# A change to a kernel

A Trainium2 kernel in raw Bass. Each change is traced through the code before it is run; then its result is given, and at the end why.

## The inputs

The reference program's inputs, by name, type and shape:

~~~text
x: float32 [8, 128, 256]
ctx_2048: float32 [8, 128, 256]
mask_Bx1x2048_bf1: bool [8, 1, 256]
mask_BxS2_ik0: int32 [8, 128]
mask_BxS2_bf1: bool [8, 128]
L0_xattn_Wq: float32 [128, 128]
L0_xattn_bq: float32 [128]
L0_xattn_Wk: float32 [128, 128]
L0_xattn_bk: float32 [128]
L0_xattn_Wv: float32 [128, 128]
L0_xattn_bv: float32 [128]
L1_xattn_q_w: float32 [256, 256]
L1_xattn_q_b: float32 [256]
L1_xattn_kv_w: float32 [256, 512]
L1_xattn_kv_b: float32 [512]
L1_xattn_out_w: float32 [256, 256]
L1_xattn_out_b: float32 [256]
L1_xattn_postnorm_w: float32 [256]
L1_xattn_mlp_w1: float32 [256, 1024]
L1_xattn_mlp_b1: float32 [1024]
L1_xattn_mlp_w2: float32 [1024, 256]
L1_xattn_mlp_b2: float32 [256]
L2_xattn_ln1_scale: float32 [256]
L2_xattn_ln1_offset: float32 [256]
L2_xattn_wq1: float32 [256, 2048]
L2_xattn_bq1: float32 [2048]
L2_xattn_wk1: float32 [256, 2048]
L2_xattn_bk1: float32 [2048]
L2_xattn_wv1: float32 [256, 2048]
L2_xattn_bv1: float32 [2048]
L2_xattn_wo1: float32 [2048, 256]
L2_xattn_bo1: float32 [256]
L2_xattn_bias_k1: float32 [1, 1, 16, 128]
L2_xattn_bias_v1: float32 [1, 1, 16, 128]
L2_xattn_ln2_scale: float32 [256]
L2_xattn_ln2_offset: float32 [256]
L2_xattn_wq2: float32 [256, 2048]
L2_xattn_bq2: float32 [2048]
L2_xattn_wk2: float32 [256, 2048]
L2_xattn_bk2: float32 [2048]
L2_xattn_wv2: float32 [256, 2048]
L2_xattn_bv2: float32 [2048]
L2_xattn_wo2: float32 [2048, 256]
L2_xattn_bo2: float32 [256]
L2_xattn_bias_k2: float32 [1, 1, 16, 128]
L2_xattn_bias_v2: float32 [1, 1, 16, 128]
L2_xattn_ln_mlp_scale: float32 [256]
L2_xattn_ln_mlp_offset: float32 [256]
L2_xattn_w_fc1: float32 [256, 1024]
L2_xattn_b_fc1: float32 [1024]
L2_xattn_w_fc2: float32 [1024, 256]
L2_xattn_b_fc2: float32 [256]
L3_xattn_ln1_w: float32 [256]
L3_xattn_ln1_b: float32 [256]
L3_xattn_q_w: float32 [256, 256]
L3_xattn_q_b: float32 [256]
L3_xattn_k_w: float32 [256, 256]
L3_xattn_k_b: float32 [256]
L3_xattn_v_w: float32 [256, 256]
L3_xattn_v_b: float32 [256]
L3_xattn_cproj_w: float32 [256, 256]
L3_xattn_cproj_b: float32 [256]
L3_xattn_ln2_w: float32 [256]
L3_xattn_ln2_b: float32 [256]
L3_xattn_fc_w: float32 [256, 1024]
L3_xattn_fc_b: float32 [1024]
L3_xattn_proj_w: float32 [1024, 256]
L3_xattn_proj_b: float32 [256]
~~~

## The kernel

This version passes the check below. Parts that the changes do not touch are left out, as marked.

~~~python
from contextlib import ExitStack
import numpy as np
import concourse.bass as bass
from concourse import mybir
F32 = mybir.dt.float32
F32R = mybir.dt.float32r
U8 = mybir.dt.uint8
I32 = mybir.dt.int32
ACT = mybir.ActivationFunctionType
ALU = mybir.AluOpType
AX = mybir.AxisListType
P = 128
B = 8
D = 256
KT = D // P
H = 16
DK2 = 128
PAIRS = H // 2
FF = 4 * D
FT = FF // P
PACK = 1024
MASKED = -float(2 ** 100)
Q0_SCALE = 8 ** -0.5
Q2_SCALE = DK2 ** -0.5
PACKS = ["L0w0"]
for _n in (["L0sel", "L1att", "L1sel", "L1w1_", "L1w2_", "L3sel"] + [f"L2p{i}_" for i in range(2 * PAIRS)]
           + ["L2w1_", "L2w2_", "L3att", "L3w1_", "L3w2_"]):
    PACKS += [_n + "0", _n + "1"]
PACK_AT = {n: i for i, n in enumerate(PACKS)}
PARTS = 4
HI_AT = {}
for _n in PACKS:
    if not _n.startswith(("L0w", "L0sel", "L1sel", "L3sel")):
        HI_AT[_n] = PARTS * sum(PACK_AT[m] % 2 == PACK_AT[_n] % 2 for m in HI_AT)
COLS = {}
for _n, _w in ([("ones0", 1), ("ones1", 1), ("L0q", 1), ("L0k", 1), ("L1q", 2), ("L1k", 2), ("L1w", 2), ("L1b1", 8)]
               + [(f"L2{s}{l}", w) for l in (1, 2) for s, w in (("q", 16), ("k", 16), ("bk", 16), ("bv", 16), ("lw", 2), ("lb", 2))]
               + [("L2mw", 2), ("L2mb", 2), ("L2b1", 8), ("L3q", 2), ("L3k", 2), ("L3lw", 2), ("L3lb", 2),
                  ("L3mw", 2), ("L3mb", 2), ("L3b1", 8)]):
    COLS[_n] = (sum(w for _, w in COLS.values()), _w)
NCOLS = sum(w for _, w in COLS.values())
ROWS = ["L0v", "L1v", "L1o", "L1b2", "L2bo1", "L2bo2", "L2b2", "L3v", "L3o", "L3b2"]
ROW_SET = 5
ATT = {
    "L0": dict(iters=8, keys=256, units=2, key_tiles=2, stack_a=2, stack_d=1),
    "L1": dict(iters=4, keys=256, units=2, key_tiles=2, stack_a=3, stack_d=2),
    "L3": dict(iters=4, keys=128, units=1, key_tiles=1, stack_a=2, stack_d=1),
}
STEPS = 4
T_LAG = 3
NORMS = ["ctx", "lat", "L1r", "L2n1", "L2n2", "L2nm", "L3n1", "L3nm"]
def att_order(ph):
    c = ATT[ph]
    U = c["units"]
    per_step = 2 * U
    per_it = STEPS * per_step
    total = c["iters"] * per_it
    prep = {"L0": [(1, "pq", 0)], "L1": [(0, "pq", 0), (1, "pk", 0), (2, "pk", 1)], "L3": [(0, "pq", 0), (0, "pk", 0)]}[ph]
    dense = {"L0": [(2 * 4 + 2, "dq", 0), (3 * 4 + 0, "dv", 0)],
             "L1": [(2 * 4 + 1, "dq", 0), (2 * 4 + 2, "dk", 0), (2 * 4 + 3, "dk", 1), (3 * 4 + 3, "dv", 0), (4 * 4 + 3, "dv", 1)],
             "L3": [(2 * 2 + 1, "dq", 0), (2 * 2 + 1, "dk", 0), (3 * 2 + 1, "dv", 0)]}[ph]
    weights = {"L0": {40: ["L1att0"], 48: ["L1att1"]}, "L1": {total + 1: ["L1w1_0"], total + 2: ["L1w1_1"]},
               "L3": {total + 1: ["L3w1_0"], total + 2: ["L3w1_1"]}}[ph]
    for _, e, k in dense:
        yield (e, 0, k)
    for _, e, k in prep:
        yield (e, 0, k)
    for u in range(total + T_LAG + 2):
        s, r = divmod(u, per_step)
        if u < total:
            yield ("S", u)
        if 0 <= u - T_LAG < total:
            yield ("T", u - T_LAG)
        if u < total:
            for at, e, k in prep:
                if r == at and s + 1 < c["iters"] * STEPS:
                    yield (e, s + 1, k)
            for at, e, k in dense:
                it, o = divmod(u - at, per_it)
                if o == 0 and it >= 0 and it + 1 < c["iters"]:
                    yield (e, it + 1, k)
        for name in weights.get(u, ()):
            yield ("w", name)
        w = u - T_LAG - 1
        if w >= 0 and w < total and w % U == U - 1:
            yield ("PV", w // U)
            if w % per_it >= per_it - 2 * U + U - 1:
                yield ("OUT", w // U // (2 * STEPS), w // U % 2)
        if w >= 1 and w % per_it == 0:
            yield ("WO", w // per_it - 1)
def late(order, kinds):
    order = list(order)
    scores = [n for n, e in enumerate(order) if e[0] == "S"]
    kept = []
    for n, e in enumerate(order):
        if e[0] in kinds and scores[0] < n < scores[-1]:
            kept.append(e)
            continue
        yield e
        if e[0] == "S":
            yield from kept
            kept = []
def wide_order():
    pairs = 2 * PAIRS
    def start(p):
        for hd in range(2):
            for ch in range(2):
                yield ("k", p, hd, ch)
        for k in range(4):
            yield ("v", p, k)
        yield ("norm", p // PAIRS)
        for hd in range(2):
            for ch in range(2):
                yield ("q", p, hd, ch)
    yield from start(0)
    for p in range(pairs):
        last = p % PAIRS == PAIRS - 1
        first = p % PAIRS == 0
        for u in range(12 if last else 8):
            g = 8 * p + u
            if u < 8:
                yield ("S", g)
            if 0 <= u - 1 < 8 or u == 0 and not first:
                yield ("T", g - 1)
            if u < 8:
                yield ("R", g)
            if u < 4 and not first:
                yield ("WO", p - 1, u)
            if u >= 8:
                yield ("WO", p, u - 8)
            if not last and u >= 4:
                yield ("v", p + 1, u - 4)
            if u < 10 and (u >= 2 or not first):
                yield ("PV", g - 2)
            if not last and u < 8:
                yield ("qk"[u // 2 % 2], p + 1, u // 4, u % 2)
            if u < 2 and p > 0:
                yield ("w", f"L2p{p}_1", 2 + u, 1)
            if u in (2, 3) and p + 1 < pairs:
                yield ("w", f"L2p{p + 1}_1", u - 2, 1)
            if 4 <= u < 8 and p + 2 < pairs:
                yield ("w", f"L2p{p + 2}_0", u - 4, 1)
            if 4 <= u < 8 and p == pairs - 1:
                yield ("w", f"L2w1_{u // 6}", 2 * (u % 2), 2)
        if last and not p == pairs - 1:
            yield from start(p + 1)
QK_AT = {}
for _n, _e in enumerate(e for e in wide_order() if e[0] in ("q", "k")):
    QK_AT[_e] = _n + 1
def mlp_order(name):
    for c in range(B // 2):
        for f2 in range(FT // 2):
            yield ("up", c, f2)
            if c == 0 and f2 in (0, 1):
                yield ("w", f"{name}w2_{f2}", 0, PARTS)
            if name == "L1" and c == 1 and f2 in (0, 2):
                yield ("w", f"L3sel{f2 // 2}", 0, PARTS)
        if c == B // 2 - 1:
            if name == "L1":
                yield ("w", "L2p0_0", 0, PARTS)
                yield ("w", "L2p0_1", 0, 2)
                yield ("w", "L2p0_1", 2, 2)
            if name == "L2":
                yield ("w", "L3att0", 0, PARTS)
                yield ("w", "L3att1", 0, PARTS)
        yield ("down", c)
def build(nc, x, ctx_in, mask_t, mask_s2, mask_s3, packs, cols, rows, l2rows, inds, ident_in, out):
    stack = ExitStack()
    with stack:
        def sb(name, shape, dt=F32):
            return stack.enter_context(nc.sbuf_tensor(name, shape, dt))
        def sem(name):
            return stack.enter_context(nc.semaphore(name))
        ps = stack.enter_context(nc.psum_tensor("ps", [P, 8, 512], F32))
        S_BANK, T_BANK, O_BANK, J_BANK = 0, 2, 4, 6
        X = sb("X", [P, B, D])
        XH = sb("XH", [P, B, D])
        wraw = sb("wraw", [P, 2, PACK])
        ident = sb("ident", [P, P])
        col = sb("col", [P, NCOLS])
        row = sb("row", [P, ROW_SET, D])
        prob = sb("prob", [P, 3, 512])
        probT = sb("probT", [P, 3, 512])
        nmax = sb("nmax", [P, 4, 4])
        psums = sb("psums", [P, 4, 4])
        prec = sb("prec", [P, 4, 4])
        st6 = sb("st6", [P, B, 6])
        mv = sb("mv", [P, B, 2])
        sd = sb("sd", [P, 6, B])
        eps = sb("eps", [P, 2])
        q0b = sb("q0b", [P, 1])
        l2q = sb("l2q", [P, 2, H])
        bvr = sb("bvr", [P, 2, 2, D])
        ct = [sb(f"ct{i}", [P, KT, B, P], F32R) for i in range(2)]
        ht = [sb(f"ht{i}", [P, KT, B, P], F32R) for i in range(2)]
        sel = sb("sel", [P, 16, P], F32R)
        indr = sb("indr", [1, 2, P], F32R)
        mb13 = sb("mb13", [1, B * P], F32R)
        mt8 = sb("mt8", [P, B, D], U8)
        mraw3 = sb("mraw3", [1, B * P], U8)
        fs = sb("fs", [P, 10264])
        rs = sb("rs", [P, 13312], F32R)
        def carve(t, at, shape):
            n = int(np.prod(shape))
            names = "abcdef"[:len(shape)]
            kw = {c: k for c, k in zip(names[1:], shape[1:])}
            v = t[:, at:at + n]
            if len(shape) > 1:
                v = v.rearrange(f"p ({' '.join(names)}) -> p {' '.join(names)}", **kw)
            return v, at + n
        def carve2(t, at, shape):
            h, at = carve(t, at, shape)
            l, at = carve(t, at, shape)
            return [h, l], at
        A0, A1, A2 = 0, 4096, 8192
        ksA, _ = carve(rs, A0, [2, 2048])
        ksB, _ = carve(rs, A1, [2, 2048])
        awA, _ = carve2(rs, A1, [4, KT, D])
        awB, _ = carve2(rs, A0, [4, KT, D])
        ks = {"L0": ksA, "L1": ksA, "L3": ksB}
        aw = {"L1": awA, "L3": awB}
        qs, o = carve(rs, A2, [2, 512])
        dq, o = carve2(rs, o, [2, D])
        dk, o = carve2(rs, o, [2, 512])
        uu, o = carve2(rs, o, [2, 2, P])
        assert o <= 13312
        mb0 = ht[1][0:1].rearrange("p f b n -> p (f b n)")
        vt, o = carve(fs, 0, [2, 2, 2, H, 32])
        ms, o = carve(fs, o, [2, B, D])
        xq, o = carve(fs, o, [D])
        w0, o = carve(fs, o, [3, P])
        msq, o = carve(fs, o, [D])
        assert o <= 10264
        pw = [carve2(rs, A0, [4, 512])[0], carve2(rs, A1, [4, 512])[0]]
        cc, o = carve2(rs, A2, [2, B, P])
        assert o <= 13312
        qT, o = carve(fs, 0, [3, B, P])
        kT, o = carve(fs, o, [3, B, P + 1])
        v2, o = carve(fs, o, [2, B, 2, P])
        assert o <= 10264
        mw1 = {m: carve2(rs, A1 if m == "L3" else A0, [KT, FF])[0] for m in ("L1", "L2", "L3")}
        mw2 = {m: carve2(rs, A0 if m == "L3" else A1, [FT, D])[0] for m in ("L1", "L2", "L3")}
        gg, o = carve2(rs, A2, [FT, D])
        assert o <= 13312
        gf, _ = carve(fs, 0, [2, 512])
        c_in, x_in = sem("constants_loaded"), sem("x_and_ctx_loaded")
        rowb_in = sem("second_rows_loaded")
        l_in = [sem(f"pack_loaded{i}") for i in range(2)]
        bv_in = [sem(f"l2_rows_loaded{i}") for i in range(2)]
        w_hi = [sem(f"weight_hi_written{i}") for i in range(2)]
        w_lo = [sem(f"weight_pack_taken{i}") for i in range(2)]
        w_v = sem("l2_v_weights_split")
        jm = sem("general_bank_filled")
        a_setup, g_setup = sem("scalar_setup"), sem("off_diagonal_zeroed")
        eps_ok = sem("eps_set")
        vzero = sem("values_zeroed")
        l0stat, l0sq, l0n = sem("l0_stats"), sem("l0_sqrt"), sem("l0_norm_factors")
        l0mul, g_link = sem("l0_x_times_deviation"), sem("pool_chain")
        xn_done = sem("l0_x_normalised")
        l0var, l0dev, fin = sem("l0_variance"), sem("l0_deviation"), sem("l0_result")
        ybias = sem("residual_biased")
        dch = sem("vector_chain")
        out_done = sem("output_written")
        A = {ph: {n: sem(f"{ph}_{n}") for n in ["hi", "dense", "stA", "stD", "vals", "sm", "mx", "ex", "rc", "nm", "tm", "teA", "teD",
                                                "pm", "oeA", "mask"] + (["xq"] if ph == "L0" else ["oeD", "done"])} for ph in ATT}
        L = {n: sem(f"L2_{n}") for n in ("qk", "v", "bv", "sm", "mx", "ex", "rc", "nm", "tm", "teA", "teD", "pm", "ch", "cl", "acc")}
        M = {m: {n: sem(f"{m}_{n}") for n in ("gelu", "lo", "out")} for m in ("L1m", "L2m", "L3m")}
        N = {n: {k: sem(f"{n}_{k}") for k in (["hi", "lo"] if n in ("ctx", "lat") else ["stat", "sq", "r", "xh", "xp", "a", "lo"])}
             for n in NORMS}
        block = stack.enter_context(nc.Block())
        def C(name, i=0):
            return col[:, COLS[name][0] + i:COLS[name][0] + i + 1]
        def R(name):
            return row[:, ROWS.index(name) % ROW_SET, :]
        def taken(eng, name):
            n = PACK_AT[name]
            eng.wait_ge(w_lo[n % 2], n // 2 + 1)
        def loaded(eng, name):
            n = PACK_AT[name]
            eng.wait_ge(l_in[n % 2], 16 * (n // 2 + 1))
        def pack_dst(name, part, parts):
            half = int(name[-1])
            base = name[:-1]
            at = half * PACK + part * (PACK // PARTS)
            cut = slice(at, at + parts * (PACK // PARTS))
            if base == "L0w":
                return [w0.rearrange("p a b -> p (a b)")]
            if base.endswith("sel"):
                return [sel[:, :, :].rearrange("p a b -> p (a b)")[:, cut]]
            if base.endswith("att"):
# ... lines 291 to 322 left out
        def _(pe):
            filled = [0]
            freed_by = [[], []]
            def j_bank():
                i = filled[0] % 2
                for s, v in freed_by[i]:
                    pe.wait_ge(s, v)
                return ps[:, J_BANK + i, :]
            def j_full(last, *frees):
                last.then_inc(jm, 1)
                freed_by[filled[0] % 2] = frees
                filled[0] += 1
            def three(dst, w, m, start, stop):
                nc.tensor.matmul(dst, w[0], m[1], start=start, stop=False)
                nc.tensor.matmul(dst, w[1], m[0], start=False, stop=False)
                return nc.tensor.matmul(dst, w[0], m[0], start=False, stop=stop)
            def both(f):
                return [f(0), f(1)]
# ... lines 341 to 355 left out
            def dense(ph, e, it, k, a):
                if ph == "L0":
                    if it == 0 and e == "dq":
                        taken(pe, "L0w0")
                    bank = j_bank()
                    if e == "dq":
                        nc.tensor.matmul(bank[:, 0:D], w0[:, 0, :], X[:, it, :], start=True, stop=True)
                        j_full(nc.tensor.matmul(bank[:, D:2 * D], w0[:, 1, :], XH[:, it, :], start=True, stop=True), (a["dense"], it + 1))
                        return
                    for t in range(2):
                        last = nc.tensor.matmul(bank[:, t * P:(t + 1) * P], XH[:, it, t * P:(t + 1) * P], w0[:, 2, :],
                                                start=True, stop=True)
                    j_full(last, (a["vals"], it + 1))
                    return
                if e == "dq":
                    if it == 0:
                        taken(pe, ph + "att0")
                        taken(pe, ph + "att1")
                    pe.wait_ge(N["lat" if ph == "L1" else "L3n1"]["lo"], it + 1)
                bb = slice(2 * it, 2 * it + 2)
                W = lambda kind, f, t: both(lambda i: aw[ph][i][:, kind, f, t * P:(t + 1) * P])
                n_hi = 3 if ph == "L1" else 2
                bank = j_bank()
                for s in range(2):
                    dst = bank[:, s * D:(s + 1) * D]
                    for f in range(KT):
                        if e == "dq":
                            last = three(dst, W(0, f, s), both(lambda i: ht[i][:, f, bb, :]), f == 0, f == KT - 1)
                        elif e == "dk" and ph == "L1":
                            src = (ct, ht)[s]
                            last = three(dst, W(1, f, k), both(lambda i: src[i][:, f, bb, :]), f == 0, f == KT - 1)
                        elif e == "dk":
                            last = three(dst, W(1, f, s), both(lambda i: ct[i][:, f, bb, :]), f == 0, f == KT - 1)
                        else:
                            src, b = ((ct, ht)[s], 2 * it + k) if ph == "L1" else (ct, 2 * it + s)
                            last = three(dst, both(lambda i: src[i][:, f, b, :]), both(lambda i: aw[ph][i][:, 2, f, :]), f == 0, f == KT - 1)
                if e == "dv":
                    j_full(last, (a["vals"], (2 * it + k if ph == "L1" else it) + 1))
                else:
                    n = n_hi * it + (1 if e == "dq" else 2 + k)
                    j_full(last, (a["hi"], n), (a["dense"], n))
            def prep(ph, e, s, gi, a):
                it, m = divmod(s, STEPS)
                if s == 0 and e == "pq":
                    pe.wait_ge(a["mask"], 1)
                    taken(pe, ph + "sel0")
                    taken(pe, ph + "sel1")
                pe.wait_ge(a["dense"], {"L0": it + 1, "L1": 3 * it + (1 if e == "pq" else 2 + m // 2),
                                        "L3": 2 * it + (1 if e == "pq" else 2)}[ph])
                nA, nD = ATT[ph]["stack_a"], ATT[ph]["stack_d"]
                bank = j_bank()
                if ph == "L0":
                    for i in range(2):
                        nc.tensor.matmul(bank[:, 0:D], sel[:, 4 * m + i, :], dq[i][:, 0, :], start=i == 0, stop=i == 1)
                    for i in range(2):
                        nc.tensor.matmul(bank[:, D:2 * D], sel[:, 4 * m + 2 + i, :], dk[i][:, 0, 0:D], start=i == 0, stop=False)
                    j_full(nc.tensor.matmul(bank[:, D:2 * D], indr[:, 0, :], mb0[:, it * D:(it + 1) * D], start=False, stop=True),
                           (a["stA"], nA * (s + 1)), (a["stD"], s + 1))
                    return
                if e == "pq":
                    for gi in range(2):
                        g = 2 * m + gi
                        for i in range(2):
                            last = nc.tensor.matmul(bank[:, gi * D:(gi + 1) * D], sel[:, 4 * (g % 4) + i, :], dq[i][:, g // 4, :],
                                                    start=i == 0, stop=i == 1)
                    j_full(last, (a["stA"], nA * s + 1))
                    return
                for g in [2 * m + gi] if ph == "L1" else [2 * m, 2 * m + 1]:
                    n, dst = (512, bank) if ph == "L1" else (D, bank[:, (g % 2) * D:(g % 2 + 1) * D])
                    for i in range(2):
                        nc.tensor.matmul(dst, sel[:, 4 * (g % 4) + 2 + i, :], dk[i][:, g // 4, 0:n], start=i == 0, stop=False,
                                         skip_group_check=True)
                    last = nc.tensor.matmul(dst[:, 0:D], indr[:, 1, :], mb13[:, 2 * it * P:(2 * it + 2) * P],
                                            start=False, stop=True, skip_group_check=True)
                j_full(last, (a["stA"], nA * s + 2 + gi), (a["stD"], nD * s + 1 + gi))
            def attention(ph):
                c, a = ATT[ph], A[ph]
                U, KTL = c["units"], c["key_tiles"]
                nh = 4 // U
                for e, i, *k in att_order(ph):
                    if e in ("dq", "dk", "dv"):
                        dense(ph, e, i, k[0], a)
                    elif e in ("pq", "pk"):
# ... lines 439 to 459 left out
                    elif e == "T":
# ... lines 461 to 466 left out
                        last.then_inc(a["tm"], 1)
                    elif e == "PV":
                        it, r = divmod(i, 2 * STEPS)
                        m, im = divmod(r, 2)
                        u1 = (i + 1) * U - 1
# ... lines 472 to 474 left out
                        if m == 0:
                            pe.wait_ge(a["vals"], 2 * it + im + 1 if ph == "L1" else it + 1)
                            if it > 0:
                                pe.wait_ge(a["oeA" if ph == "L0" else "oeD"], 2 * (it - 1) + im + 1)
                        bank = ps[:, O_BANK + im, :]
                        for st in range(2 if ph == "L0" else 1):
                            for t in range(KTL):
                                for q in range(4):
                                    slot = (i * U + q // nh) % 3
                                    c0 = ((q % nh) * KTL + t) * P
                                    if ph == "L0":
                                        v = vt[:, it % 2, st, t, 4 * q + m, :]
                                        dst = bank[32 * q:32 * q + 32, st * P:(st + 1) * P]
                                        first, stop = (m == 0 and t == 0 and st == 0), (m == 3 and t == 1)
                                    else:
                                        v = vt[:, it % 2, im, t, 4 * m + q, :]
                                        dst = bank[32 * q:32 * q + 32, (m // 2) * P:(m // 2 + 1) * P]
                                        first, stop = (m % 2 == 0 and t == 0), (m % 2 == 1 and t == KTL - 1)
                                    last = nc.tensor.matmul(dst, v, probT[:, slot, c0:c0 + P], start=first, stop=stop,
                                                            skip_group_check=True)
                        last.then_inc(a["pm"], 1)
                    elif e == "WO" and ph != "L0":
                        pe.wait_ge(a["oeD"], 2 * (i + 1))
                        bank = j_bank()
# ... lines 499 to 503 left out
            def wide():
                for e in wide_order():
# ... lines 506 to 540 left out
                    elif e[0] == "T":
# ... lines 542 to 548 left out
                        last.then_inc(L["tm"], 1)
                    elif e[0] == "PV":
                        g = e[1]
                        p, r = divmod(g, 8)
# ... lines 553 to 561 left out
                        last.then_inc(L["pm"], 1)
                    elif e[0] == "WO":
                        _, p, b2 = e
                        pe.wait_ge(L["cl"], 8 * p + 4 + b2 + 1)
# ... lines 566 to 603 left out
            def normed(name):
                return lambda k: ((N[name]["xh"], k + 1), (N[name]["xp"], k + 1))
# ... lines 606 to 614 left out
            norm("L3n1", XH, normed("L3n1"))
            attention("L3")
            norm("L3nm", XH, normed("L3nm"))
            mlp("L3", N["L3nm"])
        @block.scalar
        def _(act):
            taken = [0]
            def j_take():
                j = taken[0]
                taken[0] += 1
                act.wait_ge(jm, j + 1)
                return ps[:, J_BANK + j % 2, :]
            def j_skip():
                taken[0] += 1
            def take(name, part=0, parts=PARTS):
                if name not in HI_AT:
                    return
                loaded(act, name)
                n = PACK_AT[name]
                at = part * (PACK // PARTS)
                nc.scalar.copy(pack_dst(name, part, parts)[0], wraw[:, n % 2, at:at + parts * (PACK // PARTS)])\
                  .then_inc(w_hi[n % 2], parts)
# ... lines 637 to 657 left out
            def attention(ph):
# ... lines 659 to 661 left out
                for e, i, *k in att_order(ph):
                    if e == "dq" and ph == "L0":
                        bank = j_take()
                        if i > 0:
                            act.wait_ge(a["dense"], i)
                        nc.scalar.activation(xq, bank[:, 0:D], ACT.Identity, bias=q0b[:, :], scale=Q0_SCALE).then_inc(a["xq"], 1)
                        nc.scalar.activation(dk[0][:, 0, 0:D], bank[:, D:2 * D], ACT.Identity, bias=C("L0k")).then_inc(a["hi"], 1)
                    elif e == "w":
                        take(i)
                    elif e == "dv" or e == "WO" and ph != "L0":
                        j_skip()
                    elif e == "dk" and ph == "L1":
                        nc.scalar.activation(dk[0][:, k[0], :], j_take(), ACT.Identity, bias=C("L1k", k[0])).then_inc(a["hi"], 1)
                    elif e in ("dq", "dk"):
                        bank = j_take()
                        dst = (dq if e == "dq" else dk)[0]
                        for t in range(2):
                            last = nc.scalar.activation(dst[:, t, 0:D], bank[:, t * D:(t + 1) * D], ACT.Identity, bias=C(ph + e[1], t))
# ... lines 680 to 693 left out
                    elif e == "pk":
                        if i >= 2:
                            act.wait_ge(a["sm"], 2 * U * (i - 1))
                        else:
                            act.wait_ge(g_setup, {"L1": 2, "L3": 3}[ph])
                        bank = j_take()
                        if ph == "L1":
# ... lines 701 to 718 left out
                    elif e == "T":
                        if i % 2 == 0:
# ... lines 721 to 723 left out
                            nc.scalar.copy(probT[:, i % 3, :], ps[:, T_BANK, :]).then_inc(a["teA"], 1)
                    elif e == "OUT":
                        im = k[0]
                        act.wait_ge(a["pm"], 2 * STEPS * (i + 1) - 1 + im)
                        src = ps[:, O_BANK + im, 0:D].rearrange("p (t n) -> p t n", t=2)
                        if ph == "L0":
# ... lines 730 to 736 left out
            def wide():
                for e in wide_order():
# ... lines 739 to 741 left out
                    elif e[0] in ("q", "k"):
# ... lines 743 to 757 left out
                        last.then_inc(L["qk"], 1)
                    elif e[0] in ("v", "WO"):
                        j_skip()
                    elif e[0] == "w":
# ... lines 762 to 771 left out
                    elif e[0] == "T":
                        g = e[1]
                        if g % 2 == 0:
# ... lines 775 to 777 left out
                            nc.scalar.copy(probT[:, g % 3, 0:D], ps[:, T_BANK, 0:D]).then_inc(L["teA"], 1)
                    elif e[0] == "PV":
                        g = e[1]
                        p, r = divmod(g, 8)
# ... lines 782 to 828 left out
            norm("L3n1", ("L3lw", "L3lb"))
            attention("L3")
            norm("L3nm", ("L3mw", "L3mb"))
            mlp("L3", ACT.Gelu_apprx_tanh)
        @block.vector
        def _(dve):
            taken = [0]
            links = [0]
            def link(ins):
                links[0] += 1
                ins.then_inc(dch, 1)
                dve.wait_ge(dch, links[0])
            def j_take():
                j = taken[0]
                taken[0] += 1
                dve.wait_ge(jm, j + 1)
                return ps[:, J_BANK + j % 2, :]
            def j_skip():
                taken[0] += 1
            def f32(ap):
                return ap.bitcast(F32)
# ... lines 850 to 864 left out
            def stats(src, k, s, v):
                dve.wait_ge(s, v)
                for b in (2 * k, 2 * k + 1):
                    last = nc.vector.bn_stats(st6[:, b, :], src[:, b, :])
                if k == B // 2 - 1:
                    link(last)
# ... lines 871 to 905 left out
            def attention(ph):
                c, a = ATT[ph], A[ph]
                U, keys = c["units"], c["keys"]
                nh = 4 // U
                total = c["iters"] * STEPS * 2 * U
                def reciprocal(u):
                    dve.wait_ge(a["ex"], u + 1)
                    if u >= 4:
                        dve.wait_ge(a["nm"], u - 3)
                    nc.vector.reciprocal(prec[:, u % 4, 0:nh], psums[:, u % 4, 0:nh]).then_inc(a["rc"], 1)
                for e, i, *k in late(att_order(ph), ("dq", "dk", "dv", "pq", "pk", "OUT", "WO", "w")):
                    if e == "w":
                        take(i)
                    elif e == "dq" and ph == "L0":
                        bank = j_take()
                        dve.wait_ge(a["hi"], i + 1)
                        nc.vector.scalar_tensor_tensor(dk[1][:, 0, 0:D], bank[:, D:2 * D], C("L0k"), f32(dk[0][:, 0, 0:D]),
                                                       ALU.add, ALU.subtract)
                        dve.wait_ge(a["xq"], i + 1)
                        link(nc.vector.tensor_copy(dq[0][:, 0, :], xq))
                        nc.vector.tensor_tensor(dq[1][:, 0, :], xq, f32(dq[0][:, 0, :]), ALU.subtract).then_inc(a["dense"], 1)
                    elif e == "dv" and ph == "L0":
                        bank = j_take()
                        if i == 0:
# ... lines 930 to 940 left out
                        last.then_inc(a["vals"], 1)
                    elif e == "dk" and ph == "L1":
                        bank = j_take()
                        dve.wait_ge(a["hi"], 3 * i + 2 + k[0])
                        nc.vector.scalar_tensor_tensor(dk[1][:, k[0], :], bank, C("L1k", k[0]), f32(dk[0][:, k[0], :]),
                                                       ALU.add, ALU.subtract).then_inc(a["dense"], 1)
                    elif e in ("dq", "dk"):
                        bank = j_take()
                        dve.wait_ge(a["hi"], (3 if ph == "L1" else 2) * i + (1 if e == "dq" else 2))
                        hi, lo = dq if e == "dq" else dk
                        for t in range(2):
                            last = nc.vector.scalar_tensor_tensor(lo[:, t, 0:D], bank[:, t * D:(t + 1) * D], C(ph + e[1], t),
                                                                  f32(hi[:, t, 0:D]), ALU.add, ALU.subtract)
                        last.then_inc(a["dense"], 1)
                    elif e == "dv":
                        if i == 0:
                            dve.wait_ge(vzero, {"L1": 2, "L3": 3}[ph])
                        bank = j_take()
                        for s in range(2):
# ... lines 960 to 969 left out
                    elif e in ("pq", "pk"):
                        if i >= 2:
                            dve.wait_ge(a["sm"], 2 * U * (i - 1))
                        else:
                            dve.wait_ge(g_setup, {"L0": 1, "L1": 2, "L3": 3}[ph])
                        bank = j_take()
                        if ph == "L0":
# ... lines 977 to 990 left out
                    elif e == "S":
# ... lines 992 to 994 left out
                        if i >= 1:
                            reciprocal(i - 1)
                        if i == total - 1:
                            reciprocal(i)
                    elif e == "T":
                        if i % 2 == 1:
# ... lines 1001 to 1003 left out
                            nc.vector.tensor_copy(probT[:, i % 3, :], ps[:, T_BANK + 1, :]).then_inc(a["teD"], 1)
                    elif e == "OUT" and ph != "L0":
                        im = k[0]
                        dve.wait_ge(a["oeA"], 2 * i + im + 1)
                        nc.vector.tensor_tensor(uu[1][:, im, :, :], ps[:, O_BANK + im, 0:D].rearrange("p (t n) -> p t n", t=2),
                                                f32(uu[0][:, im, :, :]), ALU.subtract).then_inc(a["oeD"], 1)
                    elif e == "WO" and ph != "L0":
                        bank = j_take()
                        dve.wait_ge(ybias, 1 if ph == "L1" else 6)
# ... lines 1013 to 1015 left out
            def diag(v):
                return bass.AP(v.tensor, v.offset, [list(v.ap[0]), list(v.ap[1]), [40, 4], [1, 8]])
            def wide():
                for e in wide_order():
# ... lines 1020 to 1025 left out
                    elif e[0] == "v":
# ... lines 1027 to 1031 left out
                        nc.vector.tensor_tensor(v2[:, p % 2, 2 * k:2 * k + 2, :, :].rearrange("p b h n -> p b (h n)"), bank,
                                                bvr[:, p % 2, 0:1, :].broadcast_to([P, 2, D]), ALU.add).then_inc(L["v"], 1)
                    elif e[0] == "WO":
                        _, p, b2 = e
                        bank = j_take().rearrange("p (b n) -> p b n", b=2)
# ... lines 1037 to 1056 left out
                    elif e[0] == "T":
                        g = e[1]
                        if g % 2 == 1:
# ... lines 1060 to 1062 left out
                            nc.vector.tensor_copy(probT[:, g % 3, 0:D], ps[:, T_BANK + 1, 0:D]).then_inc(L["teD"], 1)
                    elif e[0] == "PV":
                        g = e[1]
                        p, r = divmod(g, 8)
# ... lines 1067 to 1072 left out
            def mlp(name, y):
                m = M[name + "m"]
                for e in mlp_order(name):
# ... lines 1076 to 1087 left out
                    else:
# ... lines 1089 to 1093 left out
                        nc.vector.tensor_tensor(dst, bank, dst, ALU.add).then_inc(m["out"], 1)
                        if name != "L3":
                            stats(X, c, m["out"], c + 1)
            nc.vector.memset(eps[:, 0:1], 1e-5)
# ... lines 1098 to 1133 left out
            norm("L1r", XH)
            nc.vector.tensor_scalar(mb13[:, :], mraw3[:, :], 0.0, MASKED, ALU.is_equal, ALU.mult).then_inc(A["L3"]["mask"], 1)
            mlp("L1", 2)
            dve.wait_ge(M["L1m"]["out"], B // 2)
# ... lines 1138 to 1142 left out
            dve.wait_ge(rowb_in, 16)
            attention("L3")
            norm("L3nm", X)
            mlp("L3", 7)
        @block.gpsimd
        def _(pool):
            glinks = [0]
            def link(ins):
                glinks[0] += 1
                ins.then_inc(g_link, 1)
                pool.wait_ge(g_link, glinks[0])
            def normalise(a, u, nh, keys, stride):
                pool.wait_ge(a["rc"], u + 1)
                pr = prob[:, u % 3, :].rearrange("p (h n) -> p h n", n=stride)[:, 0:nh, 0:keys]
                nc.gpsimd.tensor_tensor(pr, pr, prec[:, u % 4, 0:nh].unsqueeze(2).broadcast_to([P, nh, keys]), ALU.mult)\
                  .then_inc(a["nm"], 1)
            def zero_stacks(ph):
                nc.gpsimd.memset(ks[ph].rearrange("p a b -> p (a b)").bitcast(F32), 0.0).then_inc(g_setup, 1)
                nc.gpsimd.memset(fs[:, 0:4096], 0.0).then_inc(vzero, 1)
            def norm(name, src):
                n = N[name]
                pool.wait_ge(n["r"], 1)
                for b in range(1, B, 2):
                    if name == "L1r":
                        i = nc.gpsimd.tensor_scalar(XH[:, b, :], src[:, b, :], sd[:, 3, b:b + 1], None, ALU.mult)
                    else:
                        i = nc.gpsimd.tensor_scalar(XH[:, b, :], src[:, b, :], mv[:, b, 0:1], sd[:, 3, b:b + 1], ALU.subtract, ALU.mult)
                    i.then_inc(n["xp"], 1)
                pool.wait_ge(n["xh"], B // 2)
                pool.wait_ge(n["xp"], B // 2)
            def attention(ph):
                c, a = ATT[ph], A[ph]
                U, keys = c["units"], c["keys"]
                for e, i, *k in att_order(ph):
                    if e == "S":
                        normalise(a, i, 4 // U, keys, keys)
                    if ph == "L0" and e == "S" and i % (2 * U * STEPS) == 8:
                        b = i // (2 * U * STEPS)
                        pool.wait_ge(a["dense"], b + 1)
                        if b == 0:
                            pool.wait_ge(l0n, 1)
                        nc.gpsimd.tensor_scalar(X[:, b, :], ms[:, 0, b, :], mv[:, b, 0:1], sd[:, 3, b:b + 1], ALU.subtract, ALU.mult)\
                          .then_inc(xn_done, 1)
                    if ph == "L0" and e == "OUT" and k[0] == 1:
                        pool.wait_ge(a["oeA"], 2 * i + 2)
                        if i > 0:
# ... lines 1189 to 1192 left out
            def add_row(dst, name):
                nc.gpsimd.tensor_tensor(dst[:, :, :], X[:, :, :], R(name).unsqueeze(1).broadcast_to([P, B, D]), ALU.add)\
                  .then_inc(ybias, 1)
# ... lines 1196 to 1219 left out
            pool.wait_ge(M["L2m"]["out"], B // 2)
            zero_stacks("L3")
            norm("L3n1", X)
            add_row(X, "L3o")
            attention("L3")
            norm("L3nm", X)
            add_row(X, "L3b2")
def selection(ph):
    S = np.zeros((4, 4, P, P), np.float32)
    dh, heads = (8, 4) if ph == "L0" else (16, 2)
    scale = {"L0": 1.0, "L1": 1.0 / 16, "L3": 1.0 / 4}[ph]
    for g in range(4):
        for j in range(heads):
# ... lines 1233 to 1240 left out
def kernel(**inputs):
# ... lines 1242 to 1244 left out
    def tiles(w):
        return w.reshape(-1, P, w.shape[1]).transpose(1, 0, 2)
    def flat(*ws):
        return np.concatenate([w.reshape(P, -1) for w in ws], 1)
    packs = [np.concatenate([flat(*(g[f"L0_xattn_W{k}"].T for k in "qkv")), np.zeros((P, PACK - 3 * P), np.float32)], 1)]
    def add(w):
        assert w.shape == (P, 2 * PACK), w.shape
        packs.extend([w[:, :PACK], w[:, PACK:]])
    def out_rows(w):
        return w.reshape(2, 2, 4, 16, D).transpose(0, 2, 1, 3, 4).reshape(D, D)
# ... lines 1255 to 1260 left out
    add(flat(tiles(g["L1_xattn_mlp_w2"])))
    add(selection("L3"))
    for l in (1, 2):
        for p in range(PAIRS):
# ... lines 1265 to 1301 left out
    for name, a in arrays.items():
        a = np.ascontiguousarray(a)
        sent[f"in_{name}"] = a
        args.append(nc.dram_tensor(f"in_{name}", a.shape, mybir.dt.from_np(a.dtype), kind="ExternalInput").ap())
    args.append(nc.dram_tensor("out_0", (B, P, D), F32, kind="ExternalOutput").ap())
# ... lines 1307 to 1310 left out
~~~

## The check

Each version is built for the chip and then run in the instruction-level simulator with its race detector on. The run must end, and the outputs must be finite and agree with the reference within bounds. A version can fail by a data race, a semaphore race, a deadlock, NaN or inf, wrong values, a read of memory that it has not written, or a refusal by the build. The simulator fills memory that was never written with NaN and refuses most reads of bytes that still belong to an earlier tile.

## Change 1, to the kernel above

~~~diff
--- before.py
+++ after.py
@@ -48,6 +48,7 @@
 }
 STEPS = 4
 T_LAG = 3
+WO_LATE = 5 - T_LAG
 NORMS = ["ctx", "lat", "L1r", "L2n1", "L2n2", "L2nm", "L3n1", "L3nm"]
 def att_order(ph):
     c = ATT[ph]
@@ -58,19 +59,27 @@
     prep = {"L0": [(1, "pq", 0)], "L1": [(0, "pq", 0), (1, "pk", 0), (2, "pk", 1)], "L3": [(0, "pq", 0), (0, "pk", 0)]}[ph]
     dense = {"L0": [(2 * 4 + 2, "dq", 0), (3 * 4 + 0, "dv", 0)],
              "L1": [(2 * 4 + 1, "dq", 0), (2 * 4 + 2, "dk", 0), (2 * 4 + 3, "dk", 1), (3 * 4 + 3, "dv", 0), (4 * 4 + 3, "dv", 1)],
-             "L3": [(2 * 2 + 1, "dq", 0), (2 * 2 + 1, "dk", 0), (3 * 2 + 1, "dv", 0)]}[ph]
+             "L3": [(2 * 2 + 1, "dq", 0), (2 * 2 + 1, "dk", 0), (4 * 2 + 1, "dv", 0)]}[ph]
     weights = {"L0": {40: ["L1att0"], 48: ["L1att1"]}, "L1": {total + 1: ["L1w1_0"], total + 2: ["L1w1_1"]},
                "L3": {total + 1: ["L3w1_0"], total + 2: ["L3w1_1"]}}[ph]
     for _, e, k in dense:
         yield (e, 0, k)
     for _, e, k in prep:
         yield (e, 0, k)
-    for u in range(total + T_LAG + 2):
+    for u in range(total + T_LAG + 4):
         s, r = divmod(u, per_step)
         if u < total:
             yield ("S", u)
+        w = u - T_LAG - 2
+        if w >= 0 and w < total and w % U == U - 1:
+            yield ("PV", w // U)
+            if w % per_it >= per_it - 2 * U + U - 1:
+                yield ("OUT", w // U // (2 * STEPS), w // U % 2)
         if 0 <= u - T_LAG < total:
             yield ("T", u - T_LAG)
+        it = (w - (WO_LATE if ph == "L3" and u < total else 0)) // per_it - 1
+        if it >= 0 and w == (it + 1) * per_it + (WO_LATE if ph == "L3" and it + 1 < c["iters"] else 0):
+            yield ("WO", it)
         if u < total:
             for at, e, k in prep:
                 if r == at and s + 1 < c["iters"] * STEPS:
@@ -81,13 +90,6 @@
                     yield (e, it + 1, k)
         for name in weights.get(u, ()):
             yield ("w", name)
-        w = u - T_LAG - 1
-        if w >= 0 and w < total and w % U == U - 1:
-            yield ("PV", w // U)
-            if w % per_it >= per_it - 2 * U + U - 1:
-                yield ("OUT", w // U // (2 * STEPS), w // U % 2)
-        if w >= 1 and w % per_it == 0:
-            yield ("WO", w // per_it - 1)
 def late(order, kinds):
     order = list(order)
     scores = [n for n, e in enumerate(order) if e[0] == "S"]
~~~

### Trace

1. Hunks, in order.
   - New constant `WO_LATE = 5 - T_LAG` = 2.
   - L3 `dv` offset goes from 7 to 9 (J banks, `vt`, `vals`).
   - Loop length becomes total+7.
   - PV/OUT use w = u-5 instead of u-4 and are yielded before T (O banks, `probT`, `pm`, `oeA`, `oeD`, `uu`).
   - WO now comes after T and before prep/dense, two units later in L3 except for its last trip (J banks, `jm`).
   - The old PV/OUT/WO block is removed; no wait lives in it.

2. Is every PV, OUT and WO still yielded once?
   - L0: total 128, last PV w=127 at u=132; u runs to 134.
   - L1: total 64; WO at w=16,32,48,64, so u=21,37,53,69; u runs to 70.
   - L3: total 32. it=0 needs w=10, u=15, and (10-2)//8-1=0. Next come u=23 and u=31, the latter still below 32 with w=26. it=3 has w=32, u=37, no shift: 32//8-1=3. At u=32, w=27 gives it=2 but 27≠26, so no duplicate.

   All iterations are covered.

3. Does PV still meet its `probT` slots? PV(w) runs at u=w+5, after T(w+1) at u=w+4 and before T(w+2). Before, it also fell between those two. In L1, PV for w=15 reads slots 14%3=2 and 15%3=0; T(17), also slot 2, follows PV in slot 20. The T-copy waits are left out, but the T/PV sequence they count is unchanged.

4. Can S–PV–T in one slot deadlock, with ACT's S(u) possibly waiting for T(u-3), which frees `prob[u%3]`? PV then sits ahead of that T on PE. PV(u-5) needs the copy of T(u-5), handled by ACT/DVE in slot u-2, before S(u). Its other printed waits:
   - `vals`: L3 it=1 PV at u=13, `dv` at u=9. L1 im=0: 22 against 15; im=1: 24 against 19. L0: 22 against 12.
   - `oeD`: L3 OUT at u=11 and 12, drained by DVE after S(12) and S(13); PVs at u=13 and 14. L1 OUT at u=18 and 20; PVs at u=22 and 24.
   - L0 uses `oeA` with L1's spacing.

   None needs ACT work from slot u or later.

5. `late` puts DVE's J work of slot u behind S(u+1). PE reaches S(u+1) only after its slot-u fills, so three J fills in one slot could block: the third would wait on the first's DVE release. Counts:
   - L1: prep at r=0,1,2; dense at u mod 16 = 9,10,11,15,3; WO at mod 5 (r=1, beside `pk` 0). Maximum two.
   - L3: `pq`+`pk` at even u; `dq`+`dk` at mod 5; `dv` at mod 1; WO at mod 7. Maximum two. An unshifted WO at u=13 would have joined `dq`+`dk`; `WO_LATE` moves it to 15.

   At L3 slots 14–16: WO(15) takes the bank of pq(14); pq(16) that of pk(14), released after DVE S(15); pk(16) that of WO(15), released after S(16), already issued by PE. This cycle does not close.

6. Does WO wait on an OUT that DVE postpones? `pe.wait_ge(a["oeD"], 2 * (i + 1))`: in L1, OUT(0,1) at u=20 runs on DVE after S(21), and PE issues S(21) before WO(21). ACT's OUT in slot 20 needs only the PV of slot 20. L3 has three slots of margin. At L3 u=31, WO follows the last S, so `late` does not hold it. Satisfied.

7. Do J consumers stay in step? `j_take`/`j_skip` follow the same generator on ACT; `late` keeps the relative order of all J kinds, WO among them. `jm` counts agree.

8. Overwrites.
   - `vt`: L3 `dv` for it=2 at u=17 reuses half 0, last read by PV w=7 at u=12. The guard there is the `jm` wait in `j_take`: PE issues the `dv` fill after that PV.
   - `uu`: L3 OUT(1,0) at u=19 follows WO(0) at u=15; ACT's `pk` take in slot 16 waits on a `jm` count past that WO. L1: 34 against 21, likewise.
   - O banks are guarded by `oeD`/`oeA` at m==0; ACT OUT's `pm` target 7 or 8 still names the last PV of its bank.

9. Weights and the tail. L1w1 at u=65,66 writes A0 (`ksA`), whose last S is u=63, which ACT has handled. L1 `aw` at A1 is read by WO at u=69; `w2` is taken after the first `up`, whose later `jm` fill puts WO behind it. L3 mirrors this. Pool's L0 OUT moves one slot later with its `oeA` wait; the rest of that body is left out.

10. No fault found. The riskiest change is WO among J fills under `late`; the two-fill maximum with WO at mod 7 closes it. Forecast: passes, with residual risk in unseen waits.

Verdict before the run: it passes the check (chance of passing: 87 in 100).

### Result

The version passed the check.

## Why change 1 passed

A near version deadlocked:

~~~text
DeadlockException: Deadlock detected!
simulate(): machine quiescent with 44 timeline(s) still parked — deadlock:
  core 0 I-10028: parked on SemWait { wait: SyncWait { sync_type: semaphore, id: 181, ant_name: Some("L3_done"), wait_mode: sem_ge_imm, wait_value: Some(1), wait_reg: None }, receive_overhead_ns: 29 }
  core 0 I-14722: parked on SemWait { wait: SyncWait { sync_type: semaphore, id: 112, ant_name: Some("general_bank_filled"), wait_mode: sem_ge_imm, wait_value: Some(469), wait_reg: None }, receive_overhead_ns: 8 }
  core 0 I-19238: parked on SemWait { wait: SyncWait { sync_type: semaphore, id: 169, ant_name: Some(
~~~

From that version to this one:

~~~diff
--- before.py
+++ after.py
@@ -49,4 +49,5 @@
 STEPS = 4
 T_LAG = 3
+WO_LATE = 5 - T_LAG
 NORMS = ["ctx", "lat", "L1r", "L2n1", "L2n2", "L2nm", "L3n1", "L3nm"]
 def att_order(ph):
@@ -59,5 +60,5 @@
     dense = {"L0": [(2 * 4 + 2, "dq", 0), (3 * 4 + 0, "dv", 0)],
              "L1": [(2 * 4 + 1, "dq", 0), (2 * 4 + 2, "dk", 0), (2 * 4 + 3, "dk", 1), (3 * 4 + 3, "dv", 0), (4 * 4 + 3, "dv", 1)],
-             "L3": [(2 * 2 + 1, "dq", 0), (2 * 2 + 1, "dk", 0), (3 * 2 + 1, "dv", 0)]}[ph]
+             "L3": [(2 * 2 + 1, "dq", 0), (2 * 2 + 1, "dk", 0), (4 * 2 + 1, "dv", 0)]}[ph]
     weights = {"L0": {40: ["L1att0"], 48: ["L1att1"]}, "L1": {total + 1: ["L1w1_0"], total + 2: ["L1w1_1"]},
                "L3": {total + 1: ["L3w1_0"], total + 2: ["L3w1_1"]}}[ph]
@@ -77,6 +78,7 @@
         if 0 <= u - T_LAG < total:
             yield ("T", u - T_LAG)
-        if w >= 1 and w % per_it == 0:
-            yield ("WO", w // per_it - 1)
+        it = (w - (WO_LATE if ph == "L3" and u < total else 0)) // per_it - 1
+        if it >= 0 and w == (it + 1) * per_it + (WO_LATE if ph == "L3" and it + 1 < c["iters"] else 0):
+            yield ("WO", it)
         if u < total:
             for at, e, k in prep:
~~~

Easiest to break: the two general banks under `late`, which holds the vector engine's `dq`, `dk` and `WO` work of slot u until after its `S` of slot u+1.

Near version, L3: `WO` for iteration 0 came at w=8, u=13, where the dense offset 5 also yields `dq` and `dk`. `WO`, `dq`, `dk` are three fills. `dk` needs `WO`'s bank, which the vector engine drains only after its `S(14)`; the tensor queue reaches `S(14)` only past `dk`. The cycle closes. The message fits: a wait for `L3_done` at 1, likely the tensor engine's wait on that bank, and one for `general_bank_filled` at 469, likely a consumer of the missing fill. The lines that use `done` are left out.

The new condition asks for a w that is `WO_LATE` = 2 higher while scores remain, so `WO` comes at u=15, 23 and 31, away from `dq`/`dk` at 5 mod 8 and from `dv`, which the other changed line moves from 7 to 1 mod 8; the last, u=37, has no dense or prep beside it.

The kernel before the change put `WO` at u=12 behind `pq` and `pk`, also three fills, but the third took `pq`'s bank, freed by `stA` alone, by its name scalar work, which `late` does not hold.

The deciding rule is in the code: `j_bank` waits in queue order, `late` delays the release.

On a chip. No chip run of this version is shown, and a pass in the simulator leaves that open.

The trace in hindsight. The forecast was right. Step 5 decided it, naming the exact collision: "An unshifted WO at u=13 would have joined `dq`+`dk`".
Step 1 is false as a count from the kernel before the change: "two units later in L3 except for its last trip". The first `WO` moves from u=12 to u=15, three units; the last from 36 to 37, one.
Step 6, "L3 has three slots of margin", holds for the first three trips (12 to 15) only; the last has one, 36 to 37, where `late` no longer holds work.
Steps 3 and 4 rested partly on left-out waits for the T copies and the scores. The pass settles those doubts for the simulator.

To carry over. When an event that fills a shared two-bank ring moves in a software pipeline, count the fills per slot against the point where each consumer is allowed to run, and note which engine frees the bank a third fill would take.
